# A change to a kernel

A Trainium2 kernel in raw Bass. Each change is traced through the code before it is run; then its result is given, and at the end why.

## The inputs

The reference program's inputs, by name, type and shape:

~~~text
L0_attn_a_x: float32 [2, 1024, 128]
L0_attn_a_Wq: float32 [128, 128]
L0_attn_a_bq: float32 [128]
L0_attn_a_Wk: float32 [128, 128]
L0_attn_a_bk: float32 [128]
L0_attn_a_Wv: float32 [128, 128]
L0_attn_a_bv: float32 [128]
L0_attn_a_Wo: float32 [128, 128]
L0_attn_a_bo: float32 [128]
L0_attn_b_Wq: float32 [128, 128]
L0_attn_b_bq: float32 [128]
L0_attn_b_Wk: float32 [128, 128]
L0_attn_b_bk: float32 [128]
L0_attn_b_Wv: float32 [128, 128]
L0_attn_b_bv: float32 [128]
L0_attn_b_Wo: float32 [128, 128]
L0_attn_b_bo: float32 [128]
L0_ffn_gate_w: float32 [64, 128]
L0_ffn_gate_bias: float32 [64]
L0_ffn_eg_w: float32 [64, 64, 128]
L0_ffn_eu_w: float32 [64, 64, 128]
L0_ffn_ed_w: float32 [64, 128, 64]
L0_ffn_sg_w: float32 [128, 128]
L0_ffn_su_w: float32 [128, 128]
L0_ffn_sd_w: float32 [128, 128]
~~~

## The kernel

This version passes the check below. Parts that the changes do not touch are left out, as marked.

~~~python
from contextlib import ExitStack
import concourse.bass as bass
from concourse import mybir
F32 = mybir.dt.float32
BF16 = mybir.dt.bfloat16
F16 = mybir.dt.float16
I32 = mybir.dt.int32
U32 = mybir.dt.uint32
ACT = mybir.ActivationFunctionType
ALU = mybir.AluOpType
AX = mybir.AxisListType
P = 128
B, S, C = 2, 1024, 128
NT = B * S // P
TB = S // P
H, HD = 16, 8
HG = 4
G = H // HG
NG = B * G
CH = 512
# ... lines 21 to 25 left out
HALF = P // 2
PAIR = HG // 2
SPLIT_ROWS = SLOTS * HD
MAXROW = SPLIT_ROWS
KROWS = MAXROW + 3
MAX_IN = 16 * 3 * 2
VW = 32
WIN = 32
BAND = P + WIN
BARRED = -1e30
# ... lines 36 to 45 left out
    env.semaphores = []
def layer_norm(nc, ctx, env, tag):
    sb = lambda n, s: ctx.enter_context(nc.sbuf_tensor(f"{tag}_{n}", s, F32))
# ... lines 49 to 57 left out
def norm_vector(dve, env, w):
# ... lines 59 to 64 left out
    dve.tensor_scalar(w.ve[:, :], w.mv[:, :, 1], EPS, None, ALU.add).then_inc(w.var_ready, 1)
# ... lines 66 to 72 left out
    dve.scalar_tensor_tensor(w.rstd[:, :], w.r1[:, :], 1.5, w.r0[:, :], ALU.add, ALU.mult).then_inc(w.step, 1)
# ... lines 74 to 90 left out
def project_qkv(nc, env, tag):
    with ExitStack() as ctx:
        sb = lambda n, s, d: ctx.enter_context(nc.sbuf_tensor(f"{tag}_{n}", s, d))
        sem = lambda n: semaphore(nc, env, f"{tag}_{n}")
# ... lines 95 to 142 left out
        def _(dve):
# ... lines 144 to 156 left out
            for c in range(NC):
# ... lines 158 to 160 left out
                dve.tensor_tensor(env.vn[:, G * b:G * b + G, 4 * k:4 * k + 4, :].rearrange("p g a c -> p a g c"),
                                  pv[c % 2][:, :].rearrange("p (a g c) -> p a g c", a=4, g=G),
                                  bias, ALU.add).then_inc(v_out, 1)
# ... lines 164 to 174 left out
def load_group(sp, env, n, k):
    for slot, slots, *part in RUNS:
        for t, w in ((env.qs[k], 0), (env.ks[k], 1)):
            for half in range(2):
                rows = HALF * half + slot * HD
                sp.dma_start(t[rows:rows + slots * HD, :, :].rearrange("p j t -> p (j t)"),
                             env.stackn[w, n, part[w] * HD:(part[w] + slots) * HD,
                                        half * PAIR * S:(half + 1) * PAIR * S]).then_inc(env.loaded[k], 16)
def attend_full(nc, env, tag):
    STEPS = 2 * TB
# ... lines 185 to 189 left out
    with ExitStack() as ctx:
        sb = lambda n, s, d: ctx.enter_context(nc.sbuf_tensor(f"{tag}_{n}", s, d))
        ps = lambda n, s, d: ctx.enter_context(nc.psum_tensor(f"{tag}_{n}", s, d))
        sem = lambda n: semaphore(nc, env, f"{tag}_{n}")
        qs, ks, vg, loaded = env.qs, env.ks, env.vg, env.loaded
        prob = [sb(f"prob{i}", [P, 2, CH], F32) for i in range(4)]
        mx = [sb(f"mx{i}", [P, HG * TB, 2], F32) for i in range(3)]
        m1 = sb("m1", [P, HG * TB], F32)
# ... lines 198 to 200 left out
        sc = [ps(f"sc{i}", [P, CH], F32) for i in range(3)]
        st = [ps(f"st{i}", [P, 2, CH], F32) for i in range(2)]
        pv = ps("pv", [P, CH], F32)
        (v_ready, sc_done, red_done, m_step, turned, m_copied, max_ready,
         st_done, exp_done, pv_done, u_out) = map(sem, (
            "v_ready", "sc_done", "red_done", "m_step", "turned", "m_copied",
# ... lines 207 to 209 left out
        LOOPED = 6
        def stages(eng, stage):
            with eng.Fori(0, LOOPED // 3) as i:
                for k in range(3):
                    stage(i, k, True, True)
            stage(LOOPED // 3, 0, True, False)
            stage(LOOPED // 3, 1, False, False)
        def sc_bank(k, i):
            return sc[(NS * k + i) % 3]
# ... lines 219 to 226 left out
        def _(sp):
# ... lines 228 to 240 left out
            def stage(r, k, nxt, nxt2):
                n = r * 3 + k
                if nxt2:
                    sp.wait_ge(st_done, ONE + 2 * n * 2 * STEPS)
                    sp.sem_inc(env.sp_passed, 1)
                    load_group(sp, env, n + 2, (k + 2) % 3)
                if nxt:
                    max_rows(n + 1, (k + 1) % 3)
            stages(sp, stage)
            split_sync(sp, env, weights)
        @block.gpsimd
        def _(pool):
# ... lines 253 to 257 left out
            def stage(r, k, nxt, nxt2):
                n = r * 3 + k
                if nxt:
                    pool.wait_ge(pv_done, ONE + n * STEPS)
                    pool.sem_inc(env.pool_passed, 1)
                    copy_v(n + 1, (k + 1) % 3)
            stages(pool, stage)
            split_gpsimd(pool, weights)
        @block.tensor
        def _(pe):
            def score(n, k, blk, part):
                i = 4 * blk + part
                half, h = part % 2, part // 2
                jp, qt = blk // TB, blk % TB
                rows = slice(HALF * half, HALF * half + MAXROW)
                pe.wait_ge(red_done, n * NS + i + 1)
                if i == TURN_TILE and not (isinstance(n, int) and n == 0):
                    pe.wait_ge(m_copied, n)
                pe.matmul(sc_bank(k, i)[:, :], qs[k][rows, jp, qt * P:(qt + 1) * P], ks[k][rows, jp, h * CH:(h + 1) * CH],
                          start=True, stop=True).then_inc(sc_done, 1)
            def transposed(n, k, s, jp):
                qh, kc = s // TB, s % TB
                pe.wait_ge(exp_done, n * 2 * STEPS + 2 * s + jp + 1)
                for half in (1, 0):
                    rows = slice(HALF * half, HALF * half + KROWS)
                    mm = pe.matmul(st[jp][:, half, :], ks[k][rows, jp, kc * P:(kc + 1) * P],
                                   qs[k][rows, jp, qh * CH:(qh + 1) * CH], start=True, stop=True)
# ... lines 285 to 294 left out
            def turn_max(n, k, more):
                pe.wait_ge(m_step, 5 * n + 5)
                if more:
                    pe.wait_ge(red_done, (n + 1) * NS + TURN_TILE + 1)
                pe.transpose(turn_bank(k), mparts[:, :, :].rearrange("p a m -> p (a m)"),
                             env.ident16[:, :]).then_inc(turned, 1)
# ... lines 301 to 312 left out
            def stage(r, k, nxt, nxt2):
                n = r * 3 + k
                pe.wait_ge(v_ready, n + 1)
                for s in range(STEPS):
                    if s == STEPS - AHEAD and nxt2:
                        pe.wait_ge(loaded[(k + 2) % 3], (r + (k + 2) // 3) * LOADS + LOADS)
                    if s == STEPS - 1 and nxt:
                        pe.wait_ge(max_ready, MAX_IN * n + 2 * MAX_IN)
                    blocks = score_blocks(s, k, nxt, nxt2)
                    for part in range(4):
                        for off, kk, blk in blocks:
                            score(n + off, kk, blk, part)
                        if part == 0:
                            for jp in range(PAIR):
                                if s < STEPS - 1:
                                    transposed(n, k, s + 1, jp)
                                elif nxt:
                                    transposed(n + 1, (k + 1) % 3, 0, jp)
                        if part == 1:
                            weigh(n, k, s)
                    if s == STEPS - AHEAD + TURN_TILE // 4 - 1 and nxt:
                        turn_max(n + 1, (k + 1) % 3, nxt2)
            stages(pe, stage)
        @block.scalar
        def _(act):
# ... lines 338 to 343 left out
            def exponential(n, s, pr):
                e = 2 * s + pr
                act.wait_ge(st_done, ONE + 2 * (n * 2 * STEPS + e + 1))
                act.activation(prob[e % 4][:, :, :].rearrange("p a c -> p (a c)"),
                               st[pr][:, :, :].rearrange("p a c -> p (a c)"), ACT.Exp,
# ... lines 349 to 355 left out
            for pr in range(2):
                exponential(0, 0, pr)
            def stage(r, k, nxt, nxt2):
                n = r * 3 + k
                for s in range(STEPS):
                    act.wait_ge(pv_done, ONE + n * STEPS + s)
                    if s == TB:
                        sums_out(n, 0)
                    for pr in range(2):
                        if s < STEPS - 1:
                            exponential(n, s + 1, pr)
                        elif nxt:
                            exponential(n + 1, 0, pr)
                        if s == STEPS - 1 and pr == 1:
                            sums_out(n, 1)
                    if s == STEPS - AHEAD + TURN_TILE // 4 - 1 and nxt:
                        copy_max(n + 1, (k + 1) % 3)
            stages(act, stage)
        @block.vector
        def _(dve):
            dve.sem_inc(red_done, FREE_SC)
            def reduce_block(n, k, blk):
                for part in range(4):
# ... lines 379 to 381 left out
                    dve.tensor_reduce(mx[k][:, m, part // 2:part // 2 + 1], sc_bank(k, i)[:, :], AX.X, ALU.max).then_inc(red_done, 1)
            def cut_max(n, k):
                dve.wait_ge(red_done, FREE_SC + (n + 1) * NS)
                dve.tensor_reduce(m1[:, :], mx[k][:, :, :], AX.X, ALU.max, negate=True).then_inc(m_step, 1)
                if not (isinstance(n, int) and n == 0):
                    dve.wait_ge(turned, n)
                dve.wait_ge(m_step, 5 * n + 1)
                dve.tensor_copy(mparts[:, 0, :], m1[:, :]).then_inc(m_step, 1)
                dve.wait_ge(m_step, 5 * n + 2)
                dve.tensor_tensor(m2[:, :], m1[:, :], mparts[:, 0, :], ALU.subtract).then_inc(m_step, 1)
                dve.wait_ge(m_step, 5 * n + 3)
                dve.tensor_copy(mparts[:, 1, :], m2[:, :]).then_inc(m_step, 1)
                dve.wait_ge(m_step, 5 * n + 4)
                dve.tensor_tensor(mparts[:, 2, :], m2[:, :], mparts[:, 1, :], ALU.subtract).then_inc(m_step, 1)
            for blk in range(STEPS):
                reduce_block(0, 0, blk)
            cut_max(0, 0)
            for blk in range(AHEAD):
                reduce_block(1, 1, blk)
            def stage(r, k, nxt, nxt2):
                n = r * 3 + k
                for s in range(STEPS):
                    for off, kk, blk in score_blocks(s, k, nxt, nxt2):
                        reduce_block(n + off, kk, blk)
                        if blk == STEPS - 1:
                            cut_max(n + off, kk)
            stages(dve, stage)
            split_vector(dve, env, weights)
def attend_banded(nc, env, tag):
    STEPS = TB
    FREE_ST, FREE_SC = 3, 2
    ONE = 1
    AHEAD = 4
    TURN = 0
    W2 = 2 * BAND
    with ExitStack() as ctx:
        sb = lambda n, s, d: ctx.enter_context(nc.sbuf_tensor(f"{tag}_{n}", s, d))
        ps = lambda n, s, d: ctx.enter_context(nc.psum_tensor(f"{tag}_{n}", s, d))
        sem = lambda n: semaphore(nc, env, f"{tag}_{n}")
        qs, ks, vg, loaded = env.qs, env.ks, env.vg, env.loaded
        prob = [sb(f"prob{i}", [P, W2], F32) for i in range(4)]
        m1 = [sb(f"m1{i}", [P, HG, TB], F32) for i in range(3)]
        m2 = sb("m2", [P, HG * TB], F32)
        mparts = sb("mparts", [P, 3, HG * TB], BF16)
        mt = sb("mt", [3 * HG * TB, P], BF16)
        sc = [ps(f"sc{i}", [P, W2], F32) for i in range(2)]
        st = [ps(f"st{i}", [P, W2], F32) for i in range(3)]
        pv = [ps(f"pv{i}", [P, CH], F32) for i in range(2)]
        turn = ps("turn", [P, 2 * CH], BF16)
        (v_ready, sc_done, red_done, m_step, turned, m_copied, max_ready,
         st_done, exp_done, pv_done, u_out) = map(sem, (
# ... lines 433 to 446 stand in the diff
            return [(2, (k + 2) % 3, s - (STEPS - AHEAD))] if nxt2 else []
        @block.sync
        def _(sp):
            def max_rows(n, k):
                sp.wait_ge(m_copied, n + 1)
                sp.sem_inc(env.sp_passed, 1)
                for i in range(3):
                    for half in range(2):
                        row, m = HALF * half + MAXROW + i, HG * TB * i + PAIR * TB * half
                        sp.dma_start(qs[k][row:row + 1, :, :].rearrange("p j t -> p (j t)"),
                                     mt[m:m + PAIR * TB, :]).then_inc(max_ready, 16)
            load_group(sp, env, 1, 1)
            max_rows(0, 0)
            sp.wait_ge(env.stored[1], STORES)
            def stage(r, k, nxt, nxt2):
                n = r * 3 + k
                if nxt2:
                    sp.wait_ge(st_done, ONE + n * 2 * STEPS)
                    sp.sem_inc(env.sp_passed, 1)
# ... lines 466 to 472 stand in the diff
                pool.tensor_copy(vg[k][:, :, :, 0:HD],
                                 env.vn[:, bass.ds(n, 1), :, :].rearrange("p o t (j d) -> p (o t) j d", j=HG)
                                 ).then_inc(v_ready, 1)
            copy_v(0, 0)
            def stage(r, k, nxt, nxt2):
                n = r * 3 + k
                if nxt:
# ... lines 480 to 500 stand in the diff
                pe.wait_ge(exp_done, FREE_ST + n * 2 * STEPS + 2 * s + 2)
                if s == 0:
                    pe.wait_ge(u_out, ONE + n * 2)
                spans = {3: ((0, P), (P, BAND)), 7: ((0, P),)}.get(s, ((0, BAND),))
                for a, b in spans:
                    q0 = s * P + a
                    for j in range(HG):
                        mm = pe.matmul(pv[q0 // CH][32 * j:32 * j + 32, q0 % CH:q0 % CH + b - a], vg[k][:, s, j, :],
                                       prob[(2 * s + j // 2) % 4][:, (j % 2) * BAND + a:(j % 2) * BAND + b],
                                       start=s == 0 or (s == 3 and a > 0), stop=True,
                                       skip_group_check=True)
                mm.then_inc(pv_done, 1)
            def turn_max(n):
                pe.wait_ge(m_step, 4 * n + 4)
                pe.transpose(turn[0:3 * HG * TB, 0:P], mparts[:, :, :].rearrange("p a m -> p (a m)"),
                             env.ident16[:, :]).then_inc(turned, 1)
            pe.sem_inc(st_done, ONE)
            pe.sem_inc(pv_done, ONE)
            for n in range(2):
                pe.wait_ge(loaded[n], LOADS)
                for qt in range(STEPS if n == 0 else AHEAD):
                    scores(n, n, qt)
                if n == 0:
                    turn_max(0)
            def stage(r, k, nxt, nxt2):
                n = r * 3 + k
                pe.wait_ge(max_ready, MAX_IN * n + MAX_IN)
                pe.wait_ge(v_ready, n + 1)
                for s in range(STEPS):
                    width = BAND if s < STEPS - 1 else P
                    if s == STEPS - AHEAD and nxt2:
                        pe.wait_ge(loaded[(k + 2) % 3], (r + (k + 2) // 3) * LOADS + LOADS)
                    for pr in range(2):
                        e = 2 * s + pr
                        bank = st[(k + e) % 3]
                        pe.wait_ge(exp_done, n * 2 * STEPS + e + 1)
                        pe.matmul(bank[:, :], env.ident16[:, :], mask_k[:, :], start=True, stop=True)
                    for h in range(2):
                        for pr in range(2):
                            rows = slice(HALF * pr, HALF * pr + KROWS)
                            bank = st[(k + 2 * s + pr) % 3]
                            mm = pe.matmul(bank[:, h * BAND:h * BAND + width], ks[k][rows, h, s * P:(s + 1) * P],
                                           qs[k][rows, h, s * P:s * P + width], start=False, stop=True,
                                           skip_group_check=True)
                            if h == 1:
                                mm.then_inc(st_done, 1)
                    for off, kk, qt in score_blocks(s, k, nxt, nxt2):
                        scores(n + off, kk, qt)
                    if s:
                        weigh(n, k, s - 1)
# ... lines 551 to 557 stand in the diff
            act.sem_inc(u_out, ONE)
            def copy_max(n):
                act.wait_ge(turned, n + 1)
                if not (isinstance(n, int) and n == 0):
                    act.wait_ge(max_ready, n * MAX_IN)
                act.copy(mt[:, :], turn[0:3 * HG * TB, 0:P]).then_inc(m_copied, 1)
            copy_max(0)
            def stage(r, k, nxt, nxt2):
                n = r * 3 + k
                for s in range(STEPS):
                    if s >= 2:
                        act.wait_ge(pv_done, ONE + n * STEPS + s - 1)
                    for pr in range(2):
                        e = 2 * s + pr
                        act.wait_ge(st_done, ONE + n * 2 * STEPS + e + 1)
                        act.activation(prob[e % 4][:, :], st[(k + e) % 3][:, :], ACT.Exp,
                                       scale=SCALE).then_inc(exp_done, 1)
                    if s in (TB // 2, STEPS - 1):
                        half = 0 if s == TB // 2 else 1
                        act.wait_ge(pv_done, ONE + n * STEPS + TB // 2 * (half + 1))
                        act.copy(env.u[:, bass.ds(n, 1), half * CH:(half + 1) * CH].rearrange("p o c -> p (o c)"),
# ... lines 579 to 593 stand in the diff
                if not (isinstance(n, int) and n == 0):
                    dve.wait_ge(turned, n)
                dve.tensor_copy(mparts[:, 0, :], m).then_inc(m_step, 1)
                dve.wait_ge(m_step, 4 * n + 1)
                dve.tensor_tensor(m2[:, :], m, mparts[:, 0, :], ALU.subtract).then_inc(m_step, 1)
                dve.wait_ge(m_step, 4 * n + 2)
                dve.tensor_copy(mparts[:, 1, :], m2[:, :]).then_inc(m_step, 1)
                dve.wait_ge(m_step, 4 * n + 3)
                dve.tensor_tensor(mparts[:, 2, :], m2[:, :], mparts[:, 1, :], ALU.subtract).then_inc(m_step, 1)
            for qt in range(STEPS):
                reduce_tile(0, 0, qt)
            cut_max(0, 0)
            for qt in range(AHEAD):
                reduce_tile(1, 1, qt)
            def stage(r, k, nxt, nxt2):
                n = r * 3 + k
                for s in range(STEPS):
                    for off, kk, qt in score_blocks(s, k, nxt, nxt2):
# ... lines 612 to 618 stand in the diff
        ps = lambda n, s, d: ctx.enter_context(nc.psum_tensor(f"{tag}_{n}", s, d))
        sem = lambda n: semaphore(nc, env, f"{tag}_{n}")
        rden = sb("rden", [P, NT, H], F32)
        att = sb("att", [P, 2, C], F32)
        attT = sb("attT", [P, 2, C], F32)
        xb = sb("xb", [P, NT, C], F32)
        ut = [ps(f"ut{i}", [P, CH], F32) for i in range(3)]
        at = [ps(f"at{i}", [P, P], F32) for i in range(2)]
        out = [ps(f"out{i}", [P, C], F32) for i in range(2)]
        ut_done, rden_ready, att_ready, at_done, attT_ready, out_done, xb_ready, x_ready = map(sem, (
            "ut_done", "rden_ready", "att_ready", "at_done", "attT_ready", "out_done", "xb_ready", "x_ready"))
        block = ctx.enter_context(nc.Block())
        @block.tensor
        def _(pe):
            def turn(t):
                if t >= 3:
                    pe.wait_ge(att_ready, t - 2)
                for g in range(G):
                    mm = pe.transpose(ut[t % 3][:, g * P:(g + 1) * P],
                                      env.u[:, G * (t // TB) + g, (t % TB) * P:(t % TB + 1) * P], env.ident[:, :])
                mm.then_inc(ut_done, 1)
            def turn_back(t):
                pe.wait_ge(att_ready, t + 1)
                if t >= 2:
                    pe.wait_ge(attT_ready, t - 1)
                pe.transpose(at[t % 2][:, :], att[:, t % 2, :], env.ident[:, :]).then_inc(at_done, 1)
            def project(t):
                pe.wait_ge(attT_ready, t + 1)
                if t >= 2:
                    pe.wait_ge(x_ready, t - 1)
                pe.matmul(out[t % 2][:, :], attT[:, t % 2, :], env.wo[:, :], start=True, stop=True).then_inc(out_done, 1)
            turn(0)
            turn(1)
            for t in range(NT):
                if t + 2 < NT:
                    turn(t + 2)
                turn_back(t)
                if t:
                    project(t - 1)
            project(NT - 1)
        @block.scalar
        def _(act):
            for t in range(NT):
                act.wait_ge(at_done, t + 1)
                if t >= 2:
# ... lines 664 to 666 left out
        def _(dve):
            dve.tensor_tensor(xb[:, :, :], env.x[:, :, :],
                              env.bo[:, :].rearrange("p (a c) -> p a c", a=1).to_broadcast([P, NT, C]),
                              ALU.add).then_inc(xb_ready, 1)
# ... lines 671 to 681 left out
            def add(t):
                dve.wait_ge(out_done, t + 1)
                dve.tensor_tensor(env.x[:, t, :], out[t % 2][:, :], xb[:, t, :], ALU.add).then_inc(x_ready, 1)
            for t in range(NT):
                divide(t)
                if t >= 2:
                    add(t - 2)
            add(NT - 2)
            add(NT - 1)
def set_up(nc, env, d):
    with ExitStack() as ctx:
        sem = lambda n: semaphore(nc, env, f"setup_{n}")
        loaded, made, rows_set = map(sem, ("loaded", "made", "rows_set"))
        block = ctx.enter_context(nc.Block())
        @block.sync
        def _(sp):
            n = 0
            for c in range(NC):
                sp.dma_start(env.x[:, 4 * c:4 * c + 4, :], d["x"].rearrange("b s c -> (b s) c").rearrange(
                    "(t p) c -> p t c", p=P)[:, 4 * c:4 * c + 4, :]).then_inc(loaded, 16)
                n += 1
            for a in (env.a, env.b):
                for dst, src in ((a.wqk[:, :, :], d[a.tag + "wqk"]), (a.wv[:, :], d[a.tag + "wv"]),
                                 (a.wo[:, :], d[a.tag + "wo"]),
                                 (a.bqk[:, :], d[a.tag + "bqk"]),
                                 (a.bv[:, :], d[a.tag + "bv"].rearrange("(o c) -> o c", o=1).to_broadcast([P, C])),
                                 (a.bo[:, :], d[a.tag + "bo"].rearrange("(o c) -> o c", o=1).to_broadcast([P, C]))):
                    sp.dma_start(dst, src).then_inc(loaded, 16)
                    n += 1
            for dst, src in ((env.gate[:, :], d["gate"]), (env.gate_bias[:, :], d["gate_bias"].rearrange(
                    "(o c) -> o c", o=1).to_broadcast([P, 64]))):
                sp.dma_start(dst, src).then_inc(loaded, 16)
                n += 1
            sp.wait_ge(loaded, 16 * n)
        @block.vector
        def _(dve):
            for k in range(3):
                dve.memset(env.ks[k][:, :, :], 1.0).then_inc(rows_set, 1)
            for k in range(3):
                dve.memset(env.vg[k][:, :, :, :], 1.0).then_inc(rows_set, 1)
            dve.wait_ge(rows_set, 6)
        @block.gpsimd
        def _(pool):
            for m in (env.ident[:, :], env.ident16[:, :], *(m[:, :] for m in env.masks)):
                pool.memset(m, 0.0).then_inc(made, 1)
            pool.wait_ge(made, 2 + len(env.masks))
# ... lines 728 to 755 stand in the diff
        sb = lambda n, s, d: ctx.enter_context(nc.sbuf_tensor(f"{tag}_{n}", s, d))
        env.u = sb("u", [P, NG, S], F32)
        env.loaded = [semaphore(nc, env, f"{tag}_loaded{i}") for i in range(3)]
        env.stored = [semaphore(nc, env, f"{tag}_stored{b}") for b in range(B)]
        env.vn = sb("vn", [P, NG, TB, HG * HD], F32)
        with ExitStack() as c2:
            env.xnT = c2.enter_context(nc.sbuf_tensor(f"{tag}_xnT", [P, B * S], F32))
            project_qkv(nc, env, tag + "qkv")
        attend(nc, env, tag + "att")
        project_out(nc, env, tag + "out")
    end_of_layer(nc, env)
E, GROUPS, TOPG, TOPK = 64, 8, 4, 6
SHARED = 2
PAIRS = (E + SHARED) // 2
ROWS = SHARED + E
EXP_BITS = 0x7F800000
HALF_TOP = 2.0 ** 14
PIECE = 11
PIECES = [(i, j) for i in range(3) for j in range(0, PAIRS, PIECE)]
RAW_RING, CUT_RING = 5, 5
RESIDENT = len(PIECES) - RAW_RING
LOADED = 2 * len(PIECES) - RAW_RING
POOL_CUTS = (2, 5, 8)
def splitter(nc, ctx, env, d):
    sb = lambda n, s, t: ctx.enter_context(nc.sbuf_tensor(f"split_{n}", s, t))
    sem = lambda n: semaphore(nc, env, f"split_{n}")
    w = Env()
    w.raw = [sb(f"raw{i}", [P, PIECE, P], F32) for i in range(RAW_RING)]
    w.cut = [sb(f"cut{i}", [P, PIECE, 2, P], F16) for i in range(CUT_RING)]
    w.top = sb("top", [P, len(PIECES)], F32)
    w.alltop = sb("alltop", [P, len(PIECES)], F32)
    w.pow2 = sb("pow2", [P, 3], F32)
    w.scale = sb("scale", [P, 3], F32)
    w.raw_in = [sem(f"raw_in{i}") for i in range(RAW_RING)]
    w.stored = [sem(f"stored{i}") for i in range(CUT_RING)]
    w.topped, w.reduced, w.step, w.high, w.pool_high, w.low = map(sem, (
        "topped", "reduced", "step", "high", "pool_high", "low"))
    w.sources = [d[n].rearrange("p (j c) -> p j c", c=P) for n in ("wg", "wu", "wd")]
    return w
def split_load(sp, w, q):
    i, j = PIECES[q % len(PIECES)]
    sp.dma_start(w.raw[q % RAW_RING][:, :, :], w.sources[i][:, j:j + PIECE, :]).then_inc(w.raw_in[q % RAW_RING], 16)
def split_sync(sp, env, w):
    N = len(PIECES)
# ... lines 800 to 811 left out
def cut_high(eng, w, t, done):
    q = RESIDENT + t
    i = PIECES[q % len(PIECES)][0]
    eng.wait_ge(w.raw_in[q % RAW_RING], 16 * (q // RAW_RING + 1))
    if t >= CUT_RING:
        eng.wait_ge(w.stored[t % CUT_RING], 16 * (t // CUT_RING))
    eng.tensor_scalar(w.cut[t % CUT_RING][:, :, 0, :], w.raw[q % RAW_RING][:, :, :], w.scale[:, i:i + 1], None,
# ... lines 819 to 826 left out
def split_vector(dve, env, w):
    N = len(PIECES)
    for q in range(N):
        dve.wait_ge(w.raw_in[q % RAW_RING], 16 * (q // RAW_RING + 1))
        dve.tensor_reduce(w.top[:, q:q + 1], w.raw[q % RAW_RING][:, :, :].rearrange("p j c -> p (j c)"), AX.X, ALU.max,
                          apply_absolute_value=True).then_inc(w.topped, 1)
    dve.wait_ge(w.reduced, 1)
    dve.tensor_reduce(w.pow2[:, :], w.alltop[:, :].rearrange("p (i j) -> p i j", i=3), AX.X, ALU.max).then_inc(w.step, 1)
# ... lines 835 to 863 left out
def route(nc, env, tag):
    with ExitStack() as ctx:
        sb = lambda n, s, t: ctx.enter_context(nc.sbuf_tensor(f"{tag}_{n}", s, t))
        ps = lambda n, s, t: ctx.enter_context(nc.psum_tensor(f"{tag}_{n}", s, t))
        sem = lambda n: semaphore(nc, env, f"{tag}_{n}")
        sc, masked, weighted = (sb(n, [P, NT, E], F32) for n in ("sc", "masked", "weighted"))
# ... lines 870 to 877 left out
        def picker(name, n):
# ... lines 879 to 882 left out
            w.gt, w.eq, w.rank, w.keep = (sb(f"{name}_{m}", [P, NT, n], BF16) for m in ("gt", "eq", "rank", "keep"))
# ... lines 884 to 897 left out
        def _(act):
            norm_scalar(act, env, norm)
            for c in range(NC):
                act.wait_ge(lg_done, c + 1)
                act.activation(sc[:, 4 * c:4 * c + 4, :], lg[c][:, :, :], ACT.Sigmoid).then_inc(sig_ready, 1)
# ... lines 903 to 906 left out
        def _(pool):
# ... lines 908 to 913 left out
            pool.tensor_tensor(weighted[:, :, :], masked[:, :, :],
# ... lines 915 to 921 left out
        def _(dve):
            count = [0]
            def goes_on(ins):
                ins.then_inc(step, 1)
                count[0] += 1
            def done(ins):
                goes_on(ins)
# ... lines 929 to 933 left out
            def pick(w, values, n, k, fresh):
# ... lines 935 to 939 left out
                goes_on(dve.tensor_reduce(w.quota[:, :], w.above[:, :, 0:k], AX.X, ALU.add))
                flat = lambda a: a[:, :, :].rearrange("p t e -> p (t e)")
                done(dve.tensor_tensor_scan(flat(w.rank), flat(fresh), flat(w.eq), 0.0, ALU.mult, ALU.add))
                done(dve.tensor_scalar(w.quota[:, :], w.quota[:, :], -1.0, float(k), ALU.mult, ALU.add))
                done(dve.tensor_tensor(w.keep[:, :, :], w.rank[:, :, :], wide(w.quota[:, :], n), ALU.is_le))
                done(dve.tensor_tensor(w.keep[:, :, :], w.keep[:, :, :], w.eq[:, :, :], ALU.mult))
                done(dve.tensor_tensor(w.keep[:, :, :], w.keep[:, :, :], w.gt[:, :, :], ALU.add))
            norm_vector(dve, env, norm)
            for c in range(NC):
                tiles = slice(4 * c, 4 * c + 4)
                dve.wait_ge(sig_ready, c + 1)
                goes_on(dve.tensor_tensor(sc[:, tiles, :], sc[:, tiles, :], env.gate_bias[:, :].rearrange(
                    "p (o e) -> p o e", o=1).to_broadcast([P, 4, E]), ALU.add))
            dve.wait_ge(step, count[0])
            done(dve.tensor_reduce(gs[:, :, :], sc[:, :, :].rearrange("p t (g e) -> p t g e", g=GROUPS), AX.X, ALU.max))
# ... lines 955 to 957 left out
            done(dve.tensor_copy(gsel[:, :, :], of_groups.keep[:, :, :]))
            dve.tensor_tensor(square(masked), square(sc), gsel[:, :, :].rearrange(
                "p t (g o) -> p t g o", o=1).to_broadcast([P, NT, GROUPS, GROUPS]), ALU.mult).then_inc(masked_ready, 1)
            dve.wait_ge(masked_ready, 1)
            best(of_experts, masked)
            done(dve.tensor_reduce(total[:, :], of_experts.top8[:, :, 0:TOPK], AX.X, ALU.add))
            done(dve.tensor_scalar(total[:, :], total[:, :], 1e-8, None, ALU.add))
            done(dve.reciprocal(inv[:, :], total[:, :]))
            dve.tensor_scalar(inv[:, :], inv[:, :], env.unscale[:, 3:4], None, ALU.mult).then_inc(inv_ready, 1)
            pick(of_experts, masked, E, TOPK, env.fresh)
# ... lines 968 to 970 left out
            done(dve.tensor_tensor(env.comb[:, :, SHARED:ROWS], of_experts.keep[:, :, :], weighted[:, :, :], ALU.mult))
def load_matrices(sp, env, j, k):
    sp.dma_start(env.wt[k][:, :, :].rearrange("p a c -> p (a c)"), env.wsplit[j, :, :]).then_inc(env.wt_in[k], 16)
def experts(nc, env, tag, out):
# ... lines 975 to 979 left out
    with ExitStack() as ctx:
        sb = lambda n, s, t: ctx.enter_context(nc.sbuf_tensor(f"{tag}_{n}", s, t))
        ps = lambda n, s, t: ctx.enter_context(nc.psum_tensor(f"{tag}_{n}", s, t))
        sem = lambda n: semaphore(nc, env, f"{tag}_{n}")
# ... lines 984 to 1002 left out
        def looped(eng, body):
            with eng.Fori(0, ROUNDS - 1) as r:
# ... lines 1005 to 1009 left out
        def _(sp):
# ... lines 1011 to 1021 left out
            with sp.Fori(0, ROUNDS - 1) as r:
# ... lines 1023 to 1027 left out
            if out is not None:
                rows = out.rearrange("b s c -> (b s) c").rearrange("(t p) c -> p t c", p=P)
                for c in range(NC):
                    sp.wait_ge(x_ready, c + 1)
                    sp.dma_start(rows[:, 4 * c:4 * c + 4, :], env.x[:, 4 * c:4 * c + 4, :]).then_inc(out_done, 16)
                sp.wait_ge(out_done, 16 * NC)
        @block.tensor
        def _(pe):
# ... lines 1036 to 1046 left out
            def down(q, i, first, last):
                c, k = i % NC, i // NC % 3
                o = acc[c][:, :]
                skip = dict(skip_group_check=True)
                pe.wait_ge(high_ready, q + 1)
                pe.matmul(o, wt[k][:, 4, :], high[i % 3][:, :], start=first, stop=False, **skip)
# ... lines 1053 to 1068 left out
            with pe.Fori(1, ROUNDS - 1) as r:
# ... lines 1070 to 1111 left out
        def _(dve):
# ... lines 1113 to 1123 left out
                    dve.wait_ge(cb_in[k], (r + i // BODY) * 32 + 32)
                dve.wait_ge(up_ready, FREE_UP + q + 1)
                dve.wait_ge(low_ready, q + 1)
                dve.tensor_tensor(hid[i % 3][:, :], act_up[i % 3][:, :], cb[k][:, c * CH:(c + 1) * CH],
                                  ALU.mult).then_inc(hid_ready, 1)
            times_up(0, 0)
            times_up(1, 1)
            dve.wait_ge(cb_filled, 1)
            times_weight(0, 0, 0)
            def body(q, i, r, last):
                if not (last and i + 2 >= BODY):
                    dve.wait_ge(hid_ready, ONE + q)
                    times_up(q + 2, i + 2)
                if not (last and i + 1 >= BODY):
                    times_weight(q + 1, i + 1, r)
            looped(dve, body)
            for c in range(NC):
                dve.wait_ge(back_done, c + 1)
                xs = env.x[:, 4 * c:4 * c + 4, :].rearrange("p t c -> p (t c)")
                dve.tensor_tensor(xs, xs, gate[c % 2][:, :], ALU.add).then_inc(x_ready, 1)
        @block.gpsimd
        def _(pool):
            pool.sem_inc(low_ready, FREE3)
            def body(q, i, r, last):
                pool.wait_ge(high_ready, q + 1)
                pool.wait_ge(down_done, q + 1)
                pool.tensor_tensor(low[i % 3][:, :], hid[i % 3][:, :], high[i % 3][:, :], ALU.subtract).then_inc(low_ready, 1)
            looped(pool, body)
def moe(nc, env, tag, out=None):
    with ExitStack() as ctx:
        env.xh = ctx.enter_context(nc.sbuf_tensor(f"{tag}_xh", [P, B * S], F16))
        env.xl = ctx.enter_context(nc.sbuf_tensor(f"{tag}_xl", [P, B * S], F16))
        env.comb = ctx.enter_context(nc.sbuf_tensor(f"{tag}_comb", [P, NT, ROWS], F32))
        env.wt = [ctx.enter_context(nc.sbuf_tensor(f"{tag}_wt{i}", [P, 6, P], F16)) for i in range(3)]
        env.wt_in = [semaphore(nc, env, f"{tag}_wt_in{i}") for i in range(3)]
        with ExitStack() as c2:
            env.xnT = c2.enter_context(nc.sbuf_tensor(f"{tag}_xnT", [P, B * S], F32))
            route(nc, env, tag + "rt")
        experts(nc, env, tag + "ex", out)
    end_of_layer(nc, env)
def transformer(nc, d, out):
    env = Env()
    with ExitStack() as ctx:
        sb = lambda n, s, t: ctx.enter_context(nc.sbuf_tensor(n, s, t))
        env.semaphores = []
# ... lines 1169 to 1175 stand in the diff
        env.fresh_groups = sb("fresh_g", [P, NT, GROUPS], BF16)
        env.unscale = sb("unscale", [P, 5], F32)
        env.a, env.b = Env(), Env()
        for tag, a in (("a", env.a), ("b", env.b)):
            a.tag = tag
            a.wqk = sb(tag + "_wqk", [P, 2, C], F32)
            a.bqk = sb(tag + "_bqk", [P, 2], F32)
            a.wv = sb(tag + "_wv", [P, C], F32)
            a.bv = sb(tag + "_bv", [P, C], F32)
            a.wo = sb(tag + "_wo", [P, C], F32)
            a.bo = sb(tag + "_bo", [P, C], F32)
        env.sp_passed, env.pool_passed = (ctx.enter_context(nc.semaphore(n)) for n in ("sp_passed", "pool_passed"))
        env.qs = [sb(f"qs{i}", [P, PAIR, S], BF16) for i in range(3)]
        env.ks = [sb(f"ks{i}", [P, PAIR, S], BF16) for i in range(3)]
        env.sources = d
        env.vg = [sb(f"vg{i}", [P, TB, HG, VW], F32) for i in range(3)]
        env.stack = nc.dram_tensor("stack", [2, NG, 3, HD * HG, S], BF16).ap()
        env.stackn = env.stack.rearrange("w n s (d j) t -> w n (s d) (j t)", d=HD)
        env.wsplit = nc.dram_tensor("wsplit", [PAIRS, P, 6 * P], F16).ap()
        env.comb_rows = nc.dram_tensor("comb", [ROWS, B * S], F32).ap()
        env.comb2 = env.comb_rows.rearrange("(j e) t -> j e t", e=2)
        set_up(nc, env, d)
        attention(nc, env, env.a, "A", attend_full)
        moe(nc, env, "M1")
        attention(nc, env, env.b, "B", attend_banded)
        moe(nc, env, "M2", out)
def lay_out(np, inputs):
    get = lambda n: np.asarray(inputs["L0_" + n])
    by_width = lambda a: a.reshape(-1, G, HG, HD).transpose(0, 1, 3, 2).reshape(-1, C)
    d = {"x": get("attn_a_x")}
    for w in "ab":
        wq, wk, wv, wo = (get(f"attn_{w}_{n}") for n in ("Wq", "Wk", "Wv", "Wo"))
        if w == "a":
            wq, wk, wv, wo = wq.T, wk.T, wv.T, wo.T
        d[w + "wqk"] = np.stack([by_width(wq), by_width(wk)], 1)
        d[w + "bqk"] = np.stack([by_width(get(f"attn_{w}_bq"))[0], by_width(get(f"attn_{w}_bk"))[0]], 1)
        d[w + "wv"], d[w + "wo"] = wv, wo
        d[w + "bv"], d[w + "bo"] = get(f"attn_{w}_bv"), get(f"attn_{w}_bo")
    rows = lambda experts, shared: np.concatenate([shared, experts.reshape(-1, C)], 0)
    d["wg"] = rows(get("ffn_eg_w"), get("ffn_sg_w")).T
    d["wu"] = rows(get("ffn_eu_w"), get("ffn_su_w")).T
    down = rows(get("ffn_ed_w").transpose(0, 2, 1), get("ffn_sd_w").T)
    d["wd"] = down.reshape(PAIRS, P, C).transpose(1, 0, 2).reshape(P, -1)
    d["gate"] = get("ffn_gate_w").T
    d["gate_bias"] = get("ffn_gate_bias")
# ... lines 1221 to 1234 left out
~~~

## The check

Each version is built for the chip and then run in the instruction-level simulator with its race detector on. The run must end, and the outputs must be finite and agree with the reference within bounds. A version can fail by a data race, a semaphore race, a deadlock, NaN or inf, wrong values, a read of memory that it has not written, or a refusal by the build. The simulator fills memory that was never written with NaN and refuses most reads of bytes that still belong to an earlier tile.

## Change 1, to the kernel above

~~~diff
--- before.py
+++ after.py
@@ -433,14 +433,10 @@
             "v_ready", "sc_done", "red_done", "m_step", "turned", "m_copied",
             "max_ready", "st_done", "exp_done", "pv_done", "u_out"))
         block = ctx.enter_context(nc.Block())
-        mask_q, mask_q0, mask_k = env.masks
-        LOOPED = 6
-        def stages(eng, stage):
-            with eng.Fori(0, LOOPED // 3) as i:
-                for k in range(3):
-                    stage(i, k, True, True)
-            stage(LOOPED // 3, 0, True, False)
-            stage(LOOPED // 3, 1, False, False)
+        mask_q, mask_k = env.masks
+        def stages(stage):
+            for n in range(NG):
+                stage(n // 3, n % 3, n + 1 < NG, n + 2 < NG)
         def score_blocks(s, k, nxt, nxt2):
             if s < STEPS - AHEAD:
                 return [(1, (k + 1) % 3, s + AHEAD)] if nxt else []
@@ -466,7 +462,7 @@
                     load_group(sp, env, n + 2, (k + 2) % 3)
                 if nxt:
                     max_rows(n + 1, (k + 1) % 3)
-            stages(sp, stage)
+            stages(stage)
         @block.gpsimd
         def _(pool):
             def copy_v(n, k):
@@ -480,21 +476,18 @@
                     pool.wait_ge(pv_done, ONE + n * STEPS)
                     pool.sem_inc(env.pool_passed, 1)
                     copy_v(n + 1, (k + 1) % 3)
-            stages(pool, stage)
+            stages(stage)
         @block.tensor
         def _(pe):
             def scores(n, k, qt):
-                mask = mask_q if qt else mask_q0
-                for pr in range(2):
-                    pe.wait_ge(red_done, n * 2 * STEPS + 2 * qt + pr + 1)
-                    pe.matmul(sc[pr][:, :], env.ident16[:, :], mask[:, :], start=True, stop=True)
                 first = 0 if qt else WIN
                 for h in range(2):
                     for pr in range(2):
+                        if h == 0:
+                            pe.wait_ge(red_done, n * 2 * STEPS + 2 * qt + pr + 1)
                         rows = slice(HALF * pr, HALF * pr + MAXROW)
                         mm = pe.matmul(sc[pr][:, h * BAND + first:(h + 1) * BAND], qs[k][rows, h, qt * P:(qt + 1) * P],
-                                       ks[k][rows, h, qt * P - WIN + first:(qt + 1) * P], start=False, stop=True,
-                                       skip_group_check=True)
+                                       ks[k][rows, h, qt * P - WIN + first:(qt + 1) * P], start=True, stop=True)
                         if h == 1:
                             mm.then_inc(sc_done, 1)
             def weigh(n, k, s):
@@ -551,7 +544,7 @@
                     if s == STEPS - AHEAD + TURN and nxt:
                         turn_max(n + 1)
                 weigh(n, k, STEPS - 1)
-            stages(pe, stage)
+            stages(stage)
         @block.scalar
         def _(act):
             act.sem_inc(exp_done, FREE_ST)
@@ -579,15 +572,20 @@
                                  pv[half][:, :]).then_inc(u_out, 1)
                     if s == STEPS - AHEAD + TURN and nxt:
                         copy_max(n + 1)
-            stages(act, stage)
+            stages(stage)
         @block.vector
         def _(dve):
             dve.sem_inc(red_done, FREE_SC)
             def reduce_tile(n, k, qt):
+                first = 0 if qt else WIN
                 for pr in range(2):
                     dve.wait_ge(sc_done, n * 2 * STEPS + 2 * qt + pr + 1)
-                    dve.tensor_reduce(m1[k][:, 2 * pr:2 * pr + 2, qt], sc[pr][:, :].rearrange("p (h r) -> p h r", h=2),
-                                      AX.X, ALU.max, negate=True).then_inc(red_done, 1)
+                    for h in range(2):
+                        j = 2 * pr + h
+                        scores = sc[pr][:, h * BAND + first:(h + 1) * BAND]
+                        ins = dve.tensor_tensor_reduce(scores, scores, mask_q[:, first:BAND], -1.0, -BARRED, ALU.add, ALU.min,
+                                                       accum_out=m1[k][:, j, qt:qt + 1])
+                    ins.then_inc(red_done, 1)
             def cut_max(n, k):
                 m = m1[k][:, :, :].rearrange("p j t -> p (j t)")
                 dve.wait_ge(red_done, FREE_SC + (n + 1) * 2 * STEPS)
@@ -612,7 +610,7 @@
                         reduce_tile(n + off, kk, qt)
                         if qt == STEPS - 1:
                             cut_max(n + off, kk)
-            stages(dve, stage)
+            stages(stage)
 def project_out(nc, env, tag):
     with ExitStack() as ctx:
         sb = lambda n, s, d: ctx.enter_context(nc.sbuf_tensor(f"{tag}_{n}", s, d))
@@ -728,28 +726,24 @@
             for m in (env.ident, env.ident16):
                 pool.affine_select(out=m[:, :], in_=m[:, :], compare_op=ALU.not_equal, fill=1.0, base=0,
                                    pattern=[[-1, P]], channel_multiplier=1).then_inc(made, 1)
-            pool.wait_ge(made, 7)
+            pool.wait_ge(made, 6)
             def keep(m, base, step, multiplier):
                 v = m[:, :].rearrange("p (a r) -> p a r", a=2)
                 pool.affine_select(out=v, in_=v, compare_op=ALU.is_ge, fill=BARRED, base=base,
                                    pattern=[[0, 2], [step, BAND]], channel_multiplier=multiplier).then_inc(made, 1)
-            mq, mq0, mk = env.masks
-            for m in (mq, mq0):
-                keep(m, -1, 1, -1)
+            mq, mk = env.masks
+            keep(mq, -1, 1, -1)
             keep(mk, 0, 1, -1)
+            pool.wait_ge(made, 8)
+            keep(mq, WIN, -1, 1)
+            keep(mk, WIN - 1, -1, 1)
             pool.wait_ge(made, 10)
-            for m in (mq, mq0):
-                keep(m, WIN, -1, 1)
-            keep(mk, WIN - 1, -1, 1)
-            pool.wait_ge(made, 13)
-            keep(mq0, -WIN, 1, 0)
-            pool.wait_ge(made, 14)
             for m in (env.fresh, env.fresh_groups):
                 pool.memset(m[:, :, :], 1.0).then_inc(made, 1)
-            pool.wait_ge(made, 16)
+            pool.wait_ge(made, 12)
             for m in (env.fresh, env.fresh_groups):
                 pool.memset(m[:, :, 0:1], 0.0).then_inc(made, 1)
-            pool.wait_ge(made, 18)
+            pool.wait_ge(made, 14)
 def attention(nc, env, a, tag, attend):
     env.wqk, env.bqk, env.wv, env.bv, env.wo, env.bo = a.wqk, a.bqk, a.wv, a.bv, a.wo, a.bo
     with ExitStack() as ctx:
@@ -1169,7 +1163,7 @@
         env.x = sb("x_res", [P, NT, C], F32)
         env.ident = sb("ident", [P, P], F32)
         env.ident16 = sb("ident16", [P, P], BF16)
-        env.masks = [sb(f"mask{i}", [P, 2 * BAND], BF16) for i in range(3)]
+        env.masks = [sb(f"mask{i}", [P, 2 * BAND], BF16) for i in range(2)]
         env.gate = sb("gate_w", [P, E], F32)
         env.gate_bias = sb("gate_b", [P, E], F32)
         env.fresh = sb("fresh", [P, NT, E], BF16)
~~~

### Trace

1. The hunks in order.
 - `stages` in `attend_banded` becomes a Python loop over `NG`, and `env.masks` unpacks to two names.
 - The sync, gpsimd, tensor, scalar and vector callers drop the engine argument.
 - `scores` loses the mask matmuls into `sc[pr]`. Its `red_done` wait moves to `h == 0`, and each product becomes a `start=True` group.
 - `reduce_tile` replaces one `tensor_reduce` with two `tensor_tensor_reduce` instructions. They read and write `sc[pr]`, read `mask_q`, and write one column of `m1[k]` each, with one `red_done` increment per pair.
 - `set_up` renumbers the waits on `made` and drops `mq0`.
 - `env.masks` goes from 3 tensors to 2.

2. Does the unrolled loop visit the same stages? `NG = B * G = 2 * 4 = 8`. The old form ran i=0 and i=1 with k=0..2, so n=0..5 with both flags true, then (2,0,True,False) and (2,1,False,False). The new call is `stage(n // 3, n % 3, n + 1 < NG, n + 2 < NG)`.
 - n=0 gives (0,0,T,T), and n=5 gives (1,2,T,T) because 7 < 8.
 - n=6 gives (2,0,T,F), and n=7 gives (2,1,F,F).
 The sequence is the same. Inside, `n = r * 3 + k` is now always an int. `bass.ds(n, 1)` already received ints in `copy_v(0, 0)` and in the last two stages. The guard `isinstance(n, int) and n == 0` is true only for group 0, and `cut_max` and `copy_max` receive 1 or more inside stages. All five callers pass exactly `stage`, so no old signature remains.

3. The semaphore targets are unchanged by the unrolling. For loaded at n=5 (r=1, k=2): `(r + (k + 2) // 3) * LOADS + LOADS` = 3·LOADS on `loaded[1]`. Groups 1, 4 and 7 load there, so group 7 is the third load. That is right.

4. Scores on PE, first trip n=0, qt=0, first=32. DVE starts with `dve.sem_inc(red_done, FREE_SC)`, value 2.
 - h=0, pr=0 waits for 1, then writes `sc[0]` columns 32..159.
 - h=0, pr=1 waits for 2, then writes `sc[1]` columns 32..159.
 - h=1 writes columns 192..319 of each, and each increments `sc_done`, giving 1 and 2.
 At qt=1, pr=0 waits for 3, which is the increment after the reduction of (qt 0, pr 0), and pr=1 waits for 4. In the middle, n=3, qt=4, pr=1 waits for 48+8+2=58. The increments before that tile and half are 2 + 48 + 7 = 57 once the last earlier pr=0 is in, and the reduction of (qt 3, pr 1) makes it 58. Closed for every tile, since both h of one pr share the bank covered by the h=0 wait.

5. Is an accumulation lost now that `start=True` appears twice in one bank? The Trainium skill's PSUM page says a first matmul clears bits over the whole bank but not data. Each product is a complete one-matmul group with `stop=True` and disjoint columns (0..159 and 160..319), so nothing is added after the clear and the h=0 data survive. Dropping `skip_group_check` is harmless on that account: the h=0 group is closed before h=1 opens. The two row halves (`HALF * pr`) write `sc[0]` and `sc[1]`, separate tensors as before. The bank budget is 2+3+2+1=8, and 320 fp32 is 1280 bytes, within one bank.

6. Are unwritten PSUM columns read at qt=0? The removed mask matmul used to fill columns 0..31 and 160..191. The new reads are `sc[pr][:, h * BAND + first:(h + 1) * BAND]`, which are 32..159 and 192..319, exactly the columns just written. For qt≥1, first=0, so the products write 0..159 and 160..319 in full, and those are read. The key slice is `qt * P - WIN + first`: 0..128 at qt=0 and 96..256 at qt=1, in bounds. Last, qt=7: 864..1024, in bounds for S=1024.

7. Operands of the new instruction. `out` and `in0` are the same fp32 PSUM slice, and `in1` is bf16 SBUF `mask_q[:, first:BAND]`, width 128 or 160, matching. Only one tensor input is in PSUM, and the PSUM output is 4 bytes wide, so both PSUM rules hold. The output names the same elements as the input, one for one, so there is no shifted overlap. Two-port modes need SBUF on both sides, so none applies. `accum_out` is fp32 [P,1]. The two-SBUF-input quadrant hazard does not arise.

8. Arithmetic. With scale -1.0, seed `-BARRED` = 1e30, add, then min: each element is -(score + mask), and the min of those is -max(score + mask). The old instruction gave max with `negate=True`, the same value and sign. A barred element becomes about 1e30, finite, and never wins while one allowed key exists. `mask_q` keeps r ≥ p+1 and r ≤ p+32. For qt=0 and r≥32, row p still has r=p+32. Row 0 has r=32 only, which is key 0. That equals what `mask_q0` gave. The argument order scale, scalar, op0, op1 is read from the call; the Trainium skill does not give this builder's signature. The values fit that reading precisely, since 1e30 is the neutral seed for min and -1.0 the negation.

9. Column placement: j = 2*pr + h, written to `m1[k][:, j, qt:qt + 1]`. The old write to `2 * pr:2 * pr + 2` put h in the same order. All 4×8 columns are written before `cut_max` reads them.

10. Only the h=1 reduction increments `red_done`. Can PE overwrite, or `cut_max` read, before the h=0 instruction is finished? Both are VectorE instructions issued in order with no instruction between. The skill describes that queue as strict FIFO, and its VectorE page says the next operation does not start until the pipe empties, though one that is not held starts earlier. It also warns that this drain is not a data-visibility fence, but that concerns a consumer with no semaphore. Here both consumers wait on the increment of a later instruction: `cut_max` on `FREE_SC + (n + 1) * 2 * STEPS`, and PE on its tile's value. The h=1 instruction processes at least 128 elements after h=0. The pair shares no bytes: PSUM columns are disjoint and the `m1` columns differ. The order rests on the in-order engine; a small residue remains.

11. Counts: one increment per pr, 16 per group. `cut_max(0)` waits for 2+16=18, and 18 is exactly the value then. The `sc_done` wait for (0, pr 1) is 2, reached by the second h=1 matmul. While DVE works on `sc[0]`, PE may be writing `sc[1]`, a different bank. DVE's new write to `sc[0]` comes before its increment, so the next PE write is ordered.

12. Is there a deadlock from the moved wait? PE once waited for both halves before any product, and now issues the pr=0 product before the pr=1 wait. The pr=1 wait needs only `sc_done` from the previous tile, already issued. No cycle.

13. `set_up`: `made` after the memsets is 2+2=4, matching `2 + len(env.masks)`. Two ident selects make 6, two keeps 8, two keeps 10, two memsets 12, two more 14. The waits 6, 8, 10, 12 and 14 are the full totals. The in-place second keep follows the wait for 8, so it is ordered behind the first. `mask_k` still feeds the `st` matmuls.

14. SBUF shrinks by one mask. `mask_q` is written in the set-up block and read by DVE in a later block, as PE read it before. No printed line still uses `mask_q0` or a third mask.

15. Weighing: no certain fault appears on any schedule. The riskiest new access is the h=0 in-place write of `sc[pr]` with its `m1` column, closed by the `red_done` increment on the following in-order VectorE instruction. Residual doubt lies there and in the new instruction's unprinted argument rules. The forecast is that the version passes.

Verdict before the run: it passes the check (chance of passing: 84 in 100).

### Result

The version passed the check. It also gave the right result on a Trainium2 chip.

## Why change 1 passed

A near version failed with a data race:

~~~text
RaceCondition: Single-core race (core 0)
WRITE(Batt_masked0) without proper synchronization with prior op WRITE(Batt_masked0) which is DVE instruction #1172, but this WRITE is only synchronized with DVE instructions through #1171.
[cut]
~~~

From that version to this one:

~~~diff
--- before.py
+++ after.py
@@ -435,12 +435,7 @@
         block = ctx.enter_context(nc.Block())
         mask_q, mask_k = env.masks
-        masked = [sb(f"masked{i}", [P, BAND], F32) for i in range(2)]
-        LOOPED = 6
-        def stages(eng, stage):
-            with eng.Fori(0, LOOPED // 3) as i:
-                for k in range(3):
-                    stage(i, k, True, True)
-            stage(LOOPED // 3, 0, True, False)
-            stage(LOOPED // 3, 1, False, False)
+        def stages(stage):
+            for n in range(NG):
+                stage(n // 3, n % 3, n + 1 < NG, n + 2 < NG)
         def score_blocks(s, k, nxt, nxt2):
             if s < STEPS - AHEAD:
@@ -468,5 +463,5 @@
                 if nxt:
                     max_rows(n + 1, (k + 1) % 3)
-            stages(sp, stage)
+            stages(stage)
         @block.gpsimd
         def _(pool):
@@ -482,5 +477,5 @@
                     pool.sem_inc(env.pool_passed, 1)
                     copy_v(n + 1, (k + 1) % 3)
-            stages(pool, stage)
+            stages(stage)
         @block.tensor
         def _(pe):
@@ -550,5 +545,5 @@
                         turn_max(n + 1)
                 weigh(n, k, STEPS - 1)
-            stages(pe, stage)
+            stages(stage)
         @block.scalar
         def _(act):
@@ -578,5 +573,5 @@
                     if s == STEPS - AHEAD + TURN and nxt:
                         copy_max(n + 1)
-            stages(act, stage)
+            stages(stage)
         @block.vector
         def _(dve):
@@ -588,6 +583,6 @@
                     for h in range(2):
                         j = 2 * pr + h
-                        ins = dve.tensor_tensor_reduce(masked[h][:, first:BAND], sc[pr][:, h * BAND + first:(h + 1) * BAND],
-                                                       mask_q[:, first:BAND], -1.0, -BARRED, ALU.add, ALU.min,
+                        scores = sc[pr][:, h * BAND + first:(h + 1) * BAND]
+                        ins = dve.tensor_tensor_reduce(scores, scores, mask_q[:, first:BAND], -1.0, -BARRED, ALU.add, ALU.min,
                                                        accum_out=m1[k][:, j, qt:qt + 1])
                     ins.then_inc(red_done, 1)
@@ -616,5 +611,5 @@
                         if qt == STEPS - 1:
                             cut_max(n + off, kk)
-            stages(dve, stage)
+            stages(stage)
 def project_out(nc, env, tag):
     with ExitStack() as ctx:
~~~

The easiest place to break is the elementwise output of `tensor_tensor_reduce`, which only feeds `accum_out` but still writes memory. This version puts it back into `scores = sc[pr][:, h * BAND + first:(h + 1) * BAND]`.

That buffer has a round trip. DVE increments `red_done` after h=1. PE waits `n * 2 * STEPS + 2 * qt + pr + 1` before rewriting the bank. DVE waits on `sc_done` before its next write. For n=0, qt=1, pr=0 the PE wait is 3: the initial 2 plus the increment of (qt 0, pr 0). Each rewrite of a bank is thus ordered after the previous tile's reduction.

The near version wrote `masked[h][:, first:BAND]`, shared by both `pr`. The `sc_done` wait for pr=1 proves only that the previous tile's pr=1 reduction ended (at the first tile, only that `dve.sem_inc(red_done, FREE_SC)` was done), not this tile's pr=0. The message fits: synchronized through #1171, prior write #1172. Likely #1172 is a tile's (pr 0, h 0) and the reporting write is the same tile's (pr 1, h 0). The link is missing from the first tile on, so #1171 is likely the last `env.vn` addition in `project_qkv`, before this block. Of the two writes, the message numbers only #1172.

The deciding rule comes from the message: two DVE writes to the same bytes need a semaphore chain or an explicit drain between them, despite the in-order queue. The near version on the chip: not run.

The trace in hindsight. The forecast was right. Step 4 decides it, with step 11's "DVE's new write to `sc[0]` comes before its increment"; steps 5 and 6 close the two losses that removing the mask matmul could cause. The gap: no step follows one VectorE write to the next VectorE write of the same bytes, the fault of the near version; the return link through `sc_done` is missing. Step 10 asks about the right instruction but treats only its consumers and different bytes.

The result settles step 10's residue for the checker, since the single increment after h=1 was accepted, and shows that the argument order guessed in step 8 gives right values. The chip run also gave right values.

To carry over. When a reduction gains an elementwise output, trace that output as a real write: check that a semaphore chain or an explicit drain orders each reuse of its bytes after the previous write, even on one VectorE queue. A scratch tile shared by two PSUM halves lacks the chain that each half's own bank has.
